# A change to a kernel

A Trainium2 kernel in raw Bass. Each change is traced through the code before it is run; then its result is given, and at the end why.

## The inputs

From the reference program:

~~~python
kernel_name = 'mk_gnn_resnorm_d2_gnn_r8_7e9587'
~~~

The reference program's inputs, by name, type and shape:

~~~text
x: float32 [12500, 96]
src: int32 [212500]
dst: int32 [212500]
edge_attr_96: float32 [212500, 96]
L0_gnn_W: float32 [96, 96]
L0_gnn_b: float32 [96]
L1_gnn_Wq: float32 [96, 96]
L1_gnn_bq: float32 [96]
L1_gnn_Wk: float32 [96, 96]
L1_gnn_bk: float32 [96]
L1_gnn_We: float32 [96, 96]
L1_gnn_be: float32 [96]
L1_gnn_Wv: float32 [96, 96]
L1_gnn_bv: float32 [96]
~~~

## The kernel

This version passes the check below. Parts that the changes do not touch are left out, as marked.

~~~python
from contextlib import ExitStack
import concourse.bass as bass
from concourse import mybir
from concourse.alu_op_type import AluOpType as ALU
FP32 = mybir.dt.float32
I32 = mybir.dt.int32
ACT = mybir.ActivationFunctionType
AX = mybir.AxisListType
DVE_ENGINE = mybir.EngineType.DVE
PE_ENGINE = mybir.EngineType.PE
POOL_ENGINE = mybir.EngineType.Pool
ACT_ENGINE = mybir.EngineType.Activation
SP_ENGINE = mybir.EngineType.SP
P = 128
NODES, EDGES, D, HEADS = 12500, 212500, 96, 8
HD = D // HEADS
NT = -(-NODES // P)
ET = -(-EDGES // P)
G = 4
NG = -(-ET // G)
TAIL_ROWS = -(-(EDGES - (ET - 1) * P) // 32) * 32
WIN = 64
CT = 4
CN = CT * P
FULL = -(-NT // CT) - 1
NC = FULL + min(2, NT - FULL * CT)
PER = -(-(CN * EDGES) // (NODES * G * P))
LAG = 4
RINGC = 4
RN = RINGC * CN
SW = RN + WIN
SLOTS = RINGC * CT
W0 = 2 * D
R0 = 8
R1 = 6
RO = 4
RE = 4
QA = 3
PACE = 3
XP = 7
XN = NT // XP
HV = HD + 1
W1 = HEADS * HV
KV = D + W1
TINY = 1e-37
LIMIT = 64.0
EPS_MSG, EPS_LN, EPS_Z, CLIP = 1e-7, 1e-5, 1e-6, 5.0
def tiles_of_group(g):
    return min(G, ET - g * G)
def first_tile(c):
    return c * CT if c <= FULL else NT - 1
def tiles_of_chunk(c):
    return min(CT, (NT if c == NC - 1 else NT - 1) - c * CT) if c <= FULL else 1
def last_group(c):
    if c < FULL:
        return min(PER * (c + 1) + (LAG if c < FULL - 1 else 0), NG - 1)
    return NG - 1 if c == NC - 1 else (NT - 1) * EDGES // (NODES * G)
WIDE = {"turn": 1, "copy": 2, "out": 3, "stats": 4, "root": 4, "norm": 6, "turn_x1": 7, "copy_x1": 7, "project": 8,
        "evict": 8, "turn1": 2, "quot1": 2, "stats1": 3, "norm1": 5, "root1": 5}
NEAR = {"turn": 0, "copy": 0, "out": 1, "stats": 2, "root": 1, "norm": 3, "turn_x1": 3, "copy_x1": 2, "project": 3,
        "evict": 3, "turn1": 1, "quot1": 1, "stats1": 2, "norm1": 3, "root1": 3}
def wraps(c):
    return 0 < c <= FULL and c % RINGC == 0
def stage(c, name):
    return last_group(c) + (WIDE if c < FULL - 1 else NEAR)[name]
def build(nc, x, src_pt, dst_pt, first, ids, edge_t, w0, wqkv, we, out):
    ctx = ExitStack()
    with ctx:
        def sb(name, shape, dt=FP32):
            return ctx.enter_context(nc.sbuf_tensor(name, shape, dt))
        def ps(name, shape, dt=FP32):
            return ctx.enter_context(nc.psum_tensor(name, shape, dt))
        def sem(name):
            return ctx.enter_context(nc.semaphore(name))
        query = nc.dram_tensor("query", (NT * P + P, D), FP32, kind="Internal").ap()
        key_value = nc.dram_tensor("key_value", (NT * P, KV), FP32, kind="Internal").ap()
        state0 = nc.dram_tensor("state0", (NT * P, 3 * D), FP32, kind="Internal").ap()
        state1 = nc.dram_tensor("state1", (NT * P, W1), FP32, kind="Internal").ap()
        projection = nc.dram_tensor("projection", (P, D), FP32, kind="Internal").ap()
        x1 = sb("x1", [P, NT, D])
        sums0 = sb("sums0", [P, SLOTS * W0])
        sums1 = sb("sums1", [W1, SW])
        rows = sb("rows", [P, R1, G, KV])
        src_i = sb("src_i", [P, NG * G], I32)
        rel = sb("rel", [P, NG, G])
        lane = sb("lane", [P, NG, G])
        base = sb("base", [P, NG], I32)
        slot = sb("slot", [1, NG], I32)
        halves = sb("halves", [1, NG, 2], I32)
        done_to = sb("done_to", [P, (NG // PER + 2) * PER], I32)
        ahead = sb("ahead", [P, NG])
        ex = sb("ex", [P, 2, G, 2 * D])
        onehot = sb("onehot", [P, RO, G, P])
        onehot_t = sb("onehot_t", [P, 2, 2, P])
        ea = sb("ea", [D + 1, RE, G, P])
        qw = sb("qw", [P, RE, 2 * D])
        prod = sb("prod", [P, 2, G, D])
        score = sb("score", [P, 2, G, HEADS])
        vals = sb("vals", [P, 2, G, W1])
        merged = sb("merged", [P, CT, D])
        mt = sb("mt", [D + 1, CN])
        x1t = sb("x1t", [D + 1, CN])
        qkv = sb("qkv", [P, 2, CT, D + KV])
        ys = sb("ys", [P, CT, D])
        outs = sb("outs", [P, 2, CT, D])
        bn = sb("bn", [P, CT, 6])
        mv = sb("mv", [P, CT, 2])
# ... lines 108 to 116 left out
        w0_sb = sb("w0_sb", [D + 1, D])
        wqkv_sb = sb("wqkv_sb", [D + 1, D + KV])
        we_sb = sb("we_sb", [D + 1, D])
        xmax = sb("xmax", [P, XP])
        both = sb("both", [P, 2])
        lim = sb("lim", [P, 4])
        top1 = sb("top1", [1, 4])
        gneg = sb("gneg", [P, 1])
        flag = sb("flag", [1, 1], I32)
        xr = rows[:, :, :, :].rearrange("p a b c -> p (a b c)")[:, 0:R0 * G * D].rearrange(
            "p (a b c) -> p a b c", b=G, c=D)
        dst_i = qkv[:, :, :, :].rearrange("p a b c -> p (a b c)")[:, 0:NG * G].bitcast(I32)
        line = qkv[0:1, :, :, :].rearrange("p a b c -> p (a b c)")
        e_ids = line[:, 0:2 * P].bitcast(I32)
        e_state, e_row, e_diff, e_query, e_proj, e_prod = (
            line[:, lo:hi] for lo, hi in ((3 * D, 6 * D), (6 * D, 6 * D + KV), (9 * D, 11 * D), (11 * D, 12 * D),
                                          (12 * D, 13 * D), (13 * D, 14 * D)))
        onehot1 = onehot[:, :, :, :].rearrange("p a b c -> p (a b c)")[:, 0:RO * G * WIN].rearrange(
            "p (a b c) -> p a b c", b=G, c=WIN)
        banks = ps("banks", [P, 8, 512])
        ps_sum0 = [banks[:, b, 0:W0] for b in range(2)]
        ps_lane = [banks[:, b, W0:W0 + P] for b in range(2)]
        ps_mt = banks[0:D, 2, :]
        ps_relu = [banks[:, 6 + b, 0:G * D].rearrange("p (a b) -> p a b", b=D) for b in range(2)]
        ps_y = banks[:, 2, 0:CT * D].rearrange("p (a b) -> p a b", b=D)
        ps_merged = banks[:, 3, 0:CT * D].rearrange("p (a b) -> p a b", b=D)
        ps_xt = banks[0:D, 3, :]
        ps_qkv = [banks[:, 4 + b, 0:D + KV] for b in range(2)]
        ps_misc = banks[:, 7, :]
        ps_e = [banks[:, b, 0:G * D] for b in range(2)]
        ps_q = [banks[:, 2 + b, 0:G * D] for b in range(2)]
        ps_t = banks[:, 4, 0:2 * P]
        ps_sum1 = [banks[0:W1, 5 + b, 0:WIN] for b in range(2)]
        ps_iota = [banks[:, 5 + b, WIN:2 * WIN] for b in range(2)]
        ps_exp = [banks[:, 5 + b, 2 * WIN:2 * WIN + G * HEADS].rearrange("p (a b) -> p a b", b=HEADS)
                  for b in range(2)]
        ps_z = banks[:, 7, 0:CT * W1].rearrange("p (a b) -> p a b", b=W1)
        s_src = [sem(f"s_src{b}") for b in range(2)]
        s_dst = sem("s_dst")
# ... lines 156 to 170 left out
        s_p = sem("s_p")
        s_oh = sem("s_oh")
        s_lane = sem("s_lane")
        s_sum = sem("s_sum")
        s_add = sem("s_add")
# ... lines 176 to 247 left out
        why = "first nodes of the groups are node numbers, and the ring's columns are below its length"
        def irregular(engine, kind):
            engine.wait_ge(s_flag, 1)
            return nc.values_load_multi_w_load_instructions(
                flag[0:1, 0:1], engines=[kind], min_val=0, max_val=1,
                skip_runtime_bounds_check_because="it is 0 or 1")[1][0]
        def group_values(kind, table, g, top):
            n = min(4, NG - g)
            return nc.values_load_multi_w_load_instructions(
                table[0:1, g:g + n], engines=[kind], min_val=0, max_val=top,
                skip_runtime_bounds_check_because=why)[1]
        def ring(c):
            return (first_tile(c) % SLOTS) * P
        def slots(c, n):
            lo = (first_tile(c) % SLOTS) * W0
            return sums0[:, lo:lo + n * W0].rearrange("p (k c) -> p k c", c=W0)
        block = ctx.enter_context(nc.Block())
        @block.sync
        def _(sp):
            def store_tables(c):
                b, n = c % 2, tiles_of_chunk(c)
                sp.wait_ge(s_ev, first_tile(c) + n)
                lo, hi = first_tile(c) * P, (first_tile(c) + n) * P
                sp.dma_start(key_value[lo:hi, :].rearrange("(k p) c -> p k c", p=P),
                             qkv[:, b, 0:n, D:D + KV]).then_inc(s_kvw[b], 16)
                sp.dma_start(query[lo:hi, :].rearrange("(k p) c -> p k c", p=P),
                             qkv[:, b, 0:n, 0:D]).then_inc(s_qrw[b], 16)
            def store_out(c):
                b, n = c % 2, tiles_of_chunk(c)
                sp.wait_ge(s_y2, c + 1)
                sp.dma_start(out[:, first_tile(c):first_tile(c) + n, :], outs[:, b, 0:n, :]).then_inc(s_out[b], 16)
            def tables_written():
                for b in range(2):
                    sp.wait_ge(s_kvw[b], 16 * ((NC + 1 - b) // 2))
                    sp.wait_ge(s_qrw[b], 16 * ((NC + 1 - b) // 2))
            sp.dma_start(src_i[:, 0:R0 * G], src_pt[:, 0:R0 * G]).then_inc(s_src[0], 16)
            sp.dma_start(dst_i[:, :], dst_pt).then_inc(s_dst, 16)
            sp.dma_start(base[:, :], first.to_broadcast([P, NG])).then_inc(s_dst, 16)
            sp.dma_start(src_i[:, R0 * G:NG * G], src_pt[:, R0 * G:NG * G]).then_inc(s_src[1], 16)
            for b in range(XP):
                sp.dma_start(x1[:, b * XN:(b + 1) * XN, :], x[b * XN * P:(b + 1) * XN * P, :].rearrange(
# ... lines 289 to 317 left out
            with sp.If(1 - irregular(sp, SP_ENGINE)):
                def load_edges(g):
                    r, n = g % RE, tiles_of_group(g)
                    if g >= RE:
                        sp.wait_ge(s_ee, g - RE + 1)
                    sp.dma_start(ea[0:D, r, 0:n, :], edge_t[g].rearrange("c (k e) -> c k e", e=P)[:, 0:n, :]
                                 ).then_inc(s_ea[r], 16)
                def load_queries(g, node):
                    r = g % RE
                    if g >= RE:
                        sp.wait_ge(s_qe, g - RE + 1)
                    for half in range(2):
                        sp.dma_start(qw[half * WIN:(half + 1) * WIN, r, half * D:(half + 1) * D],
                                     query[bass.ds(node, WIN), :]).then_inc(s_qw[r], 16)
                for g in range(RE):
                    load_edges(g)
# ... lines 334 to 352 left out
            with sp.If(irregular(sp, SP_ENGINE)):
                flat0 = state0.rearrange("(k p) c -> p k c", p=P)
                flat1 = state1.rearrange("(k p) c -> p k c", p=P)
                sp.dma_start(flat0, zeros[:, :].unsqueeze(1).to_broadcast([P, NT, 3 * D])).then_inc(s_prep, 16)
                sp.dma_start(flat1, zeros[:, 0:W1].unsqueeze(1).to_broadcast([P, NT, W1])).then_inc(s_prep, 16)
                sp.wait_ge(s_prep, 32)
                edge_by_edge([(e_row[:, 0:D], x, "src"), (e_state, state0, "dst")], s_eids, s_load, s_new,
# ... lines 360 to 368 left out
                def project(g, k):
                    sp.dma_start(ea[0:D, 0, 0, :], edge_t[bass.ds(g, 1)].rearrange("a c n -> (a c) n")
                                 [:, k * P:(k + 1) * P]).then_inc(s_tin1, 16)
                    sp.wait_ge(s_pcp, g * G + (k + 1))
                    sp.nop(nofuse=True)
                    sp.dma_start(projection, prod[:, 0, 0, :]).then_inc(s_pst, 16)
                    sp.wait_ge(s_pst, g * (16 * G) + 16 * (k + 1))
                    sp.nop(nofuse=True)
# ... lines 377 to 379 left out
                for c in range(NC):
# ... lines 381 to 383 left out
                    with nc.allow_non_contiguous_dma(reason="the ordered path turns its rows over"):
                        sp.dma_start(sums1[:, ring(c):ring(c) + n],
                                     state1[lo:lo + n, :].rearrange("n c -> c n")).then_inc(s_back1, 16)
                    store_out(c)
                sp.nop(nofuse=True)
# ... lines 389 to 391 left out
        def _(pool):
            pool.iota(iota_i[:, :], pattern=[[1, P]], base=0, channel_multiplier=0).then_inc(s_const, 1)
            pool.memset(ident[:, :], 1.0).then_inc(s_const, 1)
            pool.wait_ge(s_const, 2)
            pool.affine_select(out=ident[:, :], in_=ident[:, :], compare_op=ALU.is_equal, fill=0.0,
                               base=0, pattern=[[-1, P]], channel_multiplier=1).then_inc(s_const, 1)
            pool.iota(done_to[:, :], pattern=[[CN, NG // PER + 2], [0, PER]], base=-CN,
                      channel_multiplier=0).then_inc(s_const, 1)
            def gather_tile(g, u, r, to, table, s):
                n = TAIL_ROWS if g * G + u == ET - 1 else P
                pool.indirect_dma_start(
                    out=to[0:n, r, u, :], out_offset=None, in_=table,
                    in_offset=bass.IndirectOffsetOnAxis(ap=src_i[0:n, g * G + u:g * G + u + 1], axis=0)
                ).then_inc(s, 16)
            def gather(g, r, to, table, s):
                for u in range(tiles_of_group(g)):
                    gather_tile(g, u, r, to, table, s)
            pool.wait_ge(s_src[0], 16)
            for g in range(R0):
                gather(g, g, xr, x, s_row[g])
            pool.wait_ge(s_src[1], 16)
            with pool.If(1 - irregular(pool, POOL_ENGINE)):
                for g in range(R0, NG):
                    pool.wait_ge(s_sum, min(g - PACE, 2 * (g - R0)) + 1)
                    gather(g, g % R0, xr, x, s_row[g % R0])
                for b in range(2):
                    pool.wait_ge(s_kvw[b], 16 * ((NC + 1 - b) // 2))
                for g in range(NG):
                    if g < PACE:
                        gather(g, g % R1, rows, key_value, s_row1[g % R1])
                    else:
                        pool.wait_ge(s_sum1, g - PACE + 1)
                        gather_tile(g, 0, g % R1, rows, key_value, s_row1[g % R1])
                        marks = ((s_tr1, g - PACE + 3), (s_ee, g - PACE + 3), (s_qe, g - PACE + 3))
                        for u in range(1, tiles_of_group(g)):
                            s_mark, n_done = marks[u - 1]
                            pool.wait_ge(s_mark, n_done)
                            gather_tile(g, u, g % R1, rows, key_value, s_row1[g % R1])
                pool.nop(nofuse=True)
        @block.tensor
        def _(pe):
            pe.wait_ge(s_const, 4)
            pe.wait_ge(s_both, 2)
            for j in range(2):
                last = nc.tensor.transpose(ps_misc[0:1, j * P:(j + 1) * P], both[:, j:j + 1], ident[:, :])
            last.then_inc(s_flat, 1)
            pe.wait_ge(s_top, 1)
# ... lines 439 to 441 left out
            def turn_merged(c):
                pe.wait_ge(s_msg, c + 1)
                if c:
                    pe.wait_ge(s_yx, c)
                for u in range(tiles_of_chunk(c)):
                    last = nc.tensor.transpose(ps_mt[:, u * P:(u + 1) * P], merged[:, u, :], ident[:, :])
                last.then_inc(s_mtr, 1)
            def nodes_out(c):
                if c == 0:
                    pe.wait_ge(s_wi, 1)
                pe.wait_ge(s_mt, c + 1)
                for u in range(tiles_of_chunk(c)):
                    last = nc.tensor.matmul(ps_y[:, u, :], mt[:, u * P:(u + 1) * P], w0_sb[:, :], start=True, stop=True)
                last.then_inc(s_y, 1)
            def turn_nodes(c):
                pe.wait_ge(s_norm, c + 1)
                if c:
                    pe.wait_ge(s_x1t, c)
                for u in range(tiles_of_chunk(c)):
                    last = nc.tensor.transpose(ps_xt[:, u * P:(u + 1) * P], x1[:, first_tile(c) + u, :], ident[:, :])
                last.then_inc(s_xtr, 1)
            def project_nodes(c):
                pe.wait_ge(s_x1t, c + 1)
                for u in range(tiles_of_chunk(c)):
                    k = first_tile(c) + u
                    if k >= 2:
                        pe.wait_ge(s_ev, k - 1)
                    nc.tensor.matmul(ps_qkv[k % 2], x1t[:, u * P:(u + 1) * P], wqkv_sb[:, :],
                                     start=True, stop=True).then_inc(s_qkv, 1)
            def turn_sums(c, n_added):
                pe.wait_ge(s_add1, n_added)
                if wraps(c):
                    pe.wait_ge(s_fold1, c // RINGC)
                if c:
                    pe.wait_ge(s_quot, c)
                for u in range(tiles_of_chunk(c)):
                    lo = ring(c) + u * P
                    last = nc.tensor.transpose(ps_z[:, u, :], sums1[:, lo:lo + P], ident[0:W1, 0:W1])
                last.then_inc(s_z, 1)
            with pe.If(1 - irregular(pe, PE_ENGINE)):
                def sum_rows(g):
                    b, r, n = g % 2, g % RO, tiles_of_group(g)
                    pe.wait_ge(s_p, g + 1)
                    for u in range(n):
                        last = nc.tensor.matmul(ps_sum0[b], onehot[:, r, u, :], ex[:, b, u, :],
                                                start=u == 0, stop=u == n - 1)
                    last.then_inc(s_sum, 1)
                def node_stages(at):
                    for c in range(NC):
                        if stage(c, "turn") == at:
                            turn_merged(c)
                        if stage(c, "out") == at:
                            nodes_out(c)
                        if stage(c, "turn_x1") == at:
                            turn_nodes(c)
                        if stage(c, "project") == at:
                            project_nodes(c)
                for g in range(NG):
                    sum_rows(g)
                    node_stages(g - 1)
                for at in range(NG - 1, NG + 9):
                    node_stages(at)
                pe.wait_ge(s_add, NG)
                pe.wait_ge(s_norm, NC)
                pe.wait_ge(s_x1t, NC)
                pe.wait_ge(s_ev, NT)
                def edge_products(g):
                    b, r = g % 2, g % RE
                    pe.wait_ge(s_ea[r], 16 * (g // RE + 1))
                    for u in range(tiles_of_group(g)):
                        last = nc.tensor.matmul(ps_e[b][:, u * D:(u + 1) * D], ea[:, r, u, :], we_sb[:, :],
                                                start=True, stop=True)
                    last.then_inc(s_ee, 1)
                def query_rows(g):
                    b, r = g % 2, g % RE
                    pe.wait_ge(s_oht, g + 1)
                    pe.wait_ge(s_qw[r], 32 * (g // RE + 1))
                    for j in range(2):
                        last = nc.tensor.matmul(ps_q[b][:, 2 * j * D:2 * (j + 1) * D], onehot_t[:, b, j, :],
                                                qw[:, r, :], start=True, stop=True)
                    last.then_inc(s_qe, 1)
                def turn_onehot(g):
                    if g < 2:
                        pe.wait_ge(s_oh1, g + 1)
                    if g == 1:
                        pe.wait_ge(s_oht, g)
                    for j in range(2):
                        last = nc.tensor.transpose(
                            ps_t[:, j * P:(j + 1) * P],
                            onehot1[:, g % RO, 2 * j:2 * j + 2, :].rearrange("p a b -> p (a b)"), ident[:, :])
                    last.then_inc(s_tr1, 1)
                def sum_values(g):
                    b, n = g % 2, tiles_of_group(g)
                    pe.wait_ge(s_vals, g + 1)
                    for u in range(n):
                        last = nc.tensor.matmul(ps_sum1[b], vals[:, b, u, :], onehot1[:, g % RO, u, :],
                                                start=u == 0, stop=u == n - 1)
                    last.then_inc(s_sum1, 1)
# ... lines 540 to 572 left out
        def _(act):
            def copy_merged(c):
                n = tiles_of_chunk(c) * P
                act.wait_ge(s_mtr, c + 1)
                if c:
                    act.wait_ge(s_y, c)
                nc.scalar.copy(mt[0:D, 0:n], ps_mt[:, 0:n]).then_inc(s_mt, 1)
            def root(c):
                n = tiles_of_chunk(c)
                act.wait_ge(s_var, c + 1)
                if c:
                    act.wait_ge(s_norm, c)
                nc.scalar.activation(std[:, 0:n], inv[:, 0:n], ACT.Sqrt).then_inc(s_std, 1)
            def copy_turned(c):
                n = tiles_of_chunk(c) * P
                act.wait_ge(s_xtr, c + 1)
                if c:
                    act.wait_ge(s_qkv, first_tile(c))
                nc.scalar.copy(x1t[0:D, 0:n], ps_xt[:, 0:n]).then_inc(s_x1t, 1)
            def copy_projected(c, n):
                if c >= 2:
                    act.wait_ge(s_kvw[c % 2], 16 * (c // 2))
                    act.wait_ge(s_qrw[c % 2], 16 * (c // 2))
                for u in range(n):
                    k = first_tile(c) + u
                    act.wait_ge(s_qkv, k + 1)
                    nc.scalar.copy(qkv[:, c % 2, u, :], ps_qkv[k % 2]).then_inc(s_ev, 1)
            def root1(c):
                n = tiles_of_chunk(c)
                act.wait_ge(s_var1, c + 1)
                nc.scalar.activation(std[:, 0:n], inv[:, 0:n], ACT.Sqrt).then_inc(s_std1, 1)
            act.wait_ge(s_init, 1)
            nc.scalar.activation(warm[:, :], zeros[0:1, 0:1], ACT.Exp)
            with act.If(1 - irregular(act, ACT_ENGINE)):
                def relu_rows(g):
                    b, r, n = g % 2, g % R0, tiles_of_group(g)
                    act.wait_ge(s_row[r], 16 * G * (g // R0) + 16 * n)
                    if g >= 2:
                        act.wait_ge(s_sum, g - 1)
                    nc.scalar.activation(ps_relu[b][:, 0:n, :], xr[:, r, 0:n, :], ACT.Relu).then_inc(s_relu, 1)
                def exp_rows(g):
                    b, n = g % 2, tiles_of_group(g)
                    act.wait_ge(s_relu, g + 1)
                    nc.scalar.activation(ex[:, b, 0:n, 0:D], ps_relu[b][:, 0:n, :], ACT.Exp,
                                         bias=gneg[:, :]).then_inc(s_exp, 1)
                def node_stages(at):
                    for c in range(NC):
                        if stage(c, "copy") == at:
                            copy_merged(c)
                        if stage(c, "root") == at:
                            root(c)
                        if stage(c, "copy_x1") == at:
                            copy_turned(c)
                        if stage(c, "evict") == at:
                            copy_projected(c, tiles_of_chunk(c) - (c == NC - 1))
                act.wait_ge(s_gneg, 1)
                for g in range(NG):
                    relu_rows(g)
                    exp_rows(g)
                    node_stages(g - 2)
                for at in range(NG - 2, NG + 9):
                    node_stages(at)
                def copy_onehot(g):
                    act.wait_ge(s_tr1, g + 1)
                    nc.scalar.copy(onehot_t[:, g % 2, :, :].rearrange("p a b -> p (a b)"), ps_t).then_inc(s_oht, 1)
                def exp_scores(g):
                    b, n = g % 2, tiles_of_group(g)
                    act.wait_ge(s_clip, g + 1)
                    nc.scalar.activation(ps_exp[b][:, 0:n, :], score[:, b, 0:n, :], ACT.Exp).then_inc(s_exp1, 1)
                copy_onehot(0)
                copy_onehot(1)
                for g in range(NG):
                    exp_scores(g)
                    if g + 2 < NG:
                        copy_onehot(g + 2)
                    for c in range(NC):
# ... lines 649 to 654 left out
            with act.If(irregular(act, ACT_ENGINE)):
                with act.Fori(0, NG * G * P) as n:
                    act.wait_ge(s_diff, n + 1)
                    nc.scalar.activation(e_diff, e_diff, ACT.Exp).then_inc(s_eexp, 1)
                for c in range(NC):
                    copy_merged(c)
# ... lines 661 to 663 left out
                with act.Fori(0, NG * G) as t:
                    act.wait_ge(s_proj, t + 1)
                    nc.scalar.copy(prod[:, 0, 0, :], ps_e[0][:, 0:D]).then_inc(s_pcp, 1)
                    with act.Fori(0, P) as u:
                        act.wait_ge(s_clip1, t * P + u + 1)
                        nc.scalar.activation(e_prod[:, 0:HEADS], e_prod[:, 0:HEADS], ACT.Exp).then_inc(s_eexp1, 1)
                for c in range(NC):
                    root1(c)
                act.nop(nofuse=True)
        @block.vector
        def _(dve):
            chain = [0]
            def link(ins):
                chain[0] += 1
                ins.then_inc(s_dve, 1)
                dve.wait_ge(s_dve, chain[0])
            V = nc.vector
# ... lines 681 to 689 left out
            V.memset(both[:, :], 0.0)
            V.memset(onehot[:, :, :, :], 0.0).then_inc(s_init, 1)
            every = sums0[:, :].rearrange("p (k c) -> p k c", c=W0)
            V.memset(every[:, :, 0:D], TINY)
            V.memset(every[:, :, D:W0], 0.0).then_inc(s_zero, 1)
            V.memset(sums1[:, :], 0.0).then_inc(s_zero1, 1)
            dve.wait_ge(s_const, 4)
# ... lines 697 to 712 left out
            V.tensor_copy(lane[:, :, :], lane[:, :, :].bitcast(I32))
            V.tensor_scalar(halves[:, :, 1], base[0:1, :], 7, SLOTS - 1, ALU.arith_shift_right, ALU.bitwise_and)
            link(V.tensor_scalar(halves[:, :, 0], halves[:, :, 0], 7, SLOTS - 1, ALU.arith_shift_right,
                                 ALU.bitwise_and))
            V.tensor_scalar(halves[:, :, :], halves[:, :, :], W0, None, ALU.mult)
            V.tensor_reduce(lim[:, 0:1], rel[:, :, :], AX.XY, ALU.max)
            V.tensor_reduce(lim[:, 1:2], rel[:, :, :], AX.XY, ALU.min)
            V.tensor_reduce(lim[:, 2:3], ahead[:, :], AX.X, ALU.max)
            link(V.tensor_reduce(lim[:, 3:4], ahead[:, :], AX.X, ALU.min))
            V.tensor_scalar(lim[:, 0:1], lim[:, 0:1], float(WIN - 1), None, ALU.is_gt)
            V.tensor_scalar(lim[:, 1:2], lim[:, 1:2], 0.0, None, ALU.is_lt)
            V.tensor_scalar(lim[:, 2:3], lim[:, 2:3], float(RN - WIN - CN), None, ALU.is_gt)
            link(V.tensor_scalar(lim[:, 3:4], lim[:, 3:4], 0.0, None, ALU.is_lt))
            dve.wait_ge(s_init, 1)
            V.tensor_reduce(both[:, 1:2], lim[:, :], AX.X, ALU.max).then_inc(s_both, 1)
            def make_onehot0(g):
                n = tiles_of_group(g)
                V.tensor_tensor(onehot[:, g % RO, 0:n, :], ps_lane[(g + 1) % 2].unsqueeze(1).to_broadcast([P, n, P]),
                                lane[:, g, 0:n].unsqueeze(2).to_broadcast([P, n, P]), ALU.is_equal).then_inc(s_oh, 1)
            def make_onehot1(g):
                n = tiles_of_group(g)
                V.tensor_tensor(onehot1[:, g % RO, 0:n, :], ps_iota[g % 2].unsqueeze(1).to_broadcast([P, n, WIN]),
                                rel[:, g, 0:n].unsqueeze(2).to_broadcast([P, n, WIN]), ALU.is_equal).then_inc(s_oh1, 1)
            for b in range(XP):
                dve.wait_ge(s_x[b], 16)
                last = V.tensor_reduce(xmax[:, b:b + 1], x1[:, b * XN:(b + 1) * XN, :], AX.XY, ALU.max)
            link(last)
            V.tensor_reduce(both[:, 0:1], xmax[:, :], AX.X, ALU.max).then_inc(s_both, 1)
            dve.wait_ge(s_flat, 1)
            link(V.tensor_reduce(top1[:, 0:2], ps_misc[0:1, 0:2 * P].rearrange("p (a b) -> p a b", b=P), AX.X, ALU.max))
            V.tensor_scalar(top1[:, 2:3], top1[:, 0:1], 0.0, -1.0, ALU.max, ALU.mult).then_inc(s_top, 1)
            link(V.tensor_scalar(top1[:, 3:4], top1[:, 0:1], LIMIT, None, ALU.is_gt))
            V.tensor_tensor(flag[:, :], top1[:, 3:4], top1[:, 1:2], ALU.max).then_inc(s_flag, 1)
            dve.wait_ge(s_spread, 1)
            V.tensor_copy(gneg[:, :], ps_misc[:, 2 * P:2 * P + 1]).then_inc(s_gneg, 1)
            def scale_weights():
                dve.wait_ge(s_w, 64)
                V.tensor_scalar(wqkv_sb[:, 0:D], wqkv_sb[:, 0:D], float(HD) ** -0.5, None, ALU.mult).then_inc(s_wi, 1)
            def messages(c):
                n = tiles_of_chunk(c)
# ... lines 753 to 759 left out
                dve.wait_ge(s_ma, 2 * c + 1)
                V.tensor_tensor(held, held, weighted, ALU.mult).then_inc(s_ma, 1)
                dve.wait_ge(s_ma, 2 * c + 2)
                V.tensor_tensor(to, held, x1[:, first_tile(c):first_tile(c) + n, :], ALU.add).then_inc(s_msg, 1)
                if first_tile(c) + SLOTS < NT:
                    V.memset(total, TINY)
                    V.memset(weighted, 0.0).then_inc(s_zero, 1)
            def node_stats(c):
                n = tiles_of_chunk(c)
                dve.wait_ge(s_y, c + 1)
                if c:
                    dve.wait_ge(s_norm, c)
                V.tensor_tensor(ys[:, 0:n, :], ps_y[:, 0:n, :], x1[:, first_tile(c):first_tile(c) + n, :], ALU.add).then_inc(s_yx, 1)
                dve.wait_ge(s_yx, c + 1)
                for u in range(n):
# ... lines 775 to 780 left out
                dve.wait_ge(s_ag, c + 1)
                V.tensor_scalar(inv[:, 0:n], mv[:, 0:n, 1], EPS_LN, None, ALU.add).then_inc(s_ve, 1)
                dve.wait_ge(s_ve, c + 1)
                V.reciprocal(inv[:, 0:n], inv[:, 0:n]).then_inc(s_var, 1)
            def node_norm(c):
                dve.wait_ge(s_std, c + 1)
                for u in range(tiles_of_chunk(c)):
                    last = V.tensor_scalar(x1[:, first_tile(c) + u, :], ys[:, u, :], mv[:, u, 0:1], std[:, u:u + 1],
                                           ALU.subtract, ALU.mult)
                last.then_inc(s_norm, 1)
            def quotients(c):
# ... lines 792 to 796 left out
                z = ps_z[:, 0:n, :].rearrange("p k (h e) -> p k h e", e=HV)
                V.tensor_scalar(zr[:, 0:n, :], z[:, :, :, HD], EPS_Z, None, ALU.add).then_inc(s_zr, 1)
                dve.wait_ge(s_zr, 2 * c + 1)
                V.reciprocal(zr[:, 0:n, :], zr[:, 0:n, :]).then_inc(s_zr, 1)
                dve.wait_ge(s_zr, 2 * c + 2)
                V.tensor_tensor(ys[:, 0:n, :].rearrange("p k (h d) -> p k h d", d=HD),
                                z[:, :, :, 0:HD],
                                zr[:, 0:n, :].unsqueeze(3).to_broadcast([P, n, HEADS, HD]), ALU.mult).then_inc(s_quot, 1)
                dve.wait_ge(s_quot, c + 1)
                V.tensor_tensor(ys[:, 0:n, :], ys[:, 0:n, :], x1[:, first_tile(c):first_tile(c) + n, :], ALU.add).then_inc(s_res, 1)
            def out_stats(c):
                n = tiles_of_chunk(c)
# ... lines 809 to 816 left out
                dve.wait_ge(s_ag1, c + 1)
                V.tensor_scalar(inv[:, 0:n], mv[:, 0:n, 1], EPS_LN, None, ALU.add).then_inc(s_ve1, 1)
                dve.wait_ge(s_ve1, c + 1)
                V.reciprocal(inv[:, 0:n], inv[:, 0:n]).then_inc(s_var1, 1)
            def out_norm(c):
                dve.wait_ge(s_std1, c + 1)
                if c >= 2:
                    dve.wait_ge(s_out[c % 2], 16 * (c // 2))
                for u in range(tiles_of_chunk(c)):
                    last = V.tensor_scalar(outs[:, c % 2, u, :], ys[:, u, :], mv[:, u, 0:1], std[:, u:u + 1],
                                           ALU.subtract, ALU.mult)
                last.then_inc(s_y2, 1)
            with dve.If(1 - irregular(dve, DVE_ENGINE)):
                def weigh_rows(g):
                    b, n = g % 2, tiles_of_group(g)
                    dve.wait_ge(s_exp, g + 1)
                    V.scalar_tensor_tensor(out=ex[:, b, 0:n, D:2 * D], in0=ps_relu[b][:, 0:n, :], scalar=EPS_MSG,
                                           in1=ex[:, b, 0:n, 0:D], op0=ALU.add, op1=ALU.mult).then_inc(s_p, 1)
                def add_rows(g, low, high):
                    dve.wait_ge(s_sum, g + 1)
                    if g:
                        dve.wait_ge(s_add, g)
                    else:
                        dve.wait_ge(s_zero, 1)
                    acc = sums0[0:WIN, bass.ds(low, W0)]
                    V.tensor_tensor(acc, acc, ps_sum0[g % 2][0:WIN, :], ALU.add)
                    acc = sums0[WIN:P, bass.ds(high, W0)]
                    V.tensor_tensor(acc, acc, ps_sum0[g % 2][WIN:P, :], ALU.add).then_inc(s_add, 1)
                def copy_projected_end():
                    c, u, k = NC - 1, tiles_of_chunk(NC - 1) - 1, NT - 1
                    if c >= 2:
                        dve.wait_ge(s_kvw[c % 2], 16 * (c // 2))
                        dve.wait_ge(s_qrw[c % 2], 16 * (c // 2))
                    dve.wait_ge(s_qkv, k + 1)
                    V.tensor_copy(qkv[:, c % 2, u, :], ps_qkv[k % 2]).then_inc(s_ev, 1)
                def node_stages(at):
                    for c in range(NC):
                        if last_group(c) == at:
                            dve.wait_ge(s_add, at + 1)
                            messages(c)
                        if stage(c, "stats") == at:
                            node_stats(c)
                        if stage(c, "norm") == at:
                            node_norm(c)
                for b in range(2):
                    V.tensor_copy(ps_lane[b], iota_w[:, :]).then_inc(s_lane, 1)
                dve.wait_ge(s_lane, 2)
                make_onehot0(0)
                make_onehot0(1)
                for g in range(NG + 1):
                    if g < NG:
                        weigh_rows(g)
                    if g == R0:
                        scale_weights()
                    if g:
                        if (g - 1) % 2 == 0:
                            m = 2 * min(2, NG - g + 1)
                            ats = nc.values_load_multi_w_load_instructions(
                                halves[0:1, g - 1:g - 1 + m // 2, :].rearrange("p a b -> p (a b)"),
                                engines=[DVE_ENGINE], min_val=0, max_val=(SLOTS - 1) * W0,
                                skip_runtime_bounds_check_because=why)[1]
                        k = 2 * ((g - 1) % 2)
                        add_rows(g - 1, ats[k], ats[k + 1])
                    if g + 2 < NG:
                        make_onehot0(g + 2)
                    if g:
                        node_stages(g - 1)
                for at in range(NG, NG + 7):
                    node_stages(at)
                copy_projected_end()
                def key_products(g):
                    b, r, n = g % 2, g % R1, tiles_of_group(g)
                    dve.wait_ge(s_row1[r], 16 * G * (g // R1) + 16 * n)
                    dve.wait_ge(s_qe, g + 1)
                    V.tensor_tensor(prod[:, b, 0:n, :], rows[:, r, 0:n, 0:D],
                                    ps_q[b][:, 0:n * D].rearrange("p (a b) -> p a b", b=D), ALU.mult).then_inc(s_pk, 1)
                def weigh_values(g):
                    b, r, n = g % 2, g % R1, tiles_of_group(g)
                    dve.wait_ge(s_exp1, g + 1)
                    V.tensor_tensor(vals[:, b, 0:n, :].rearrange("p a (h e) -> p a h e", e=HV),
                                    rows[:, r, 0:n, D:KV].rearrange("p a (h e) -> p a h e", e=HV),
                                    ps_exp[b][:, 0:n, :].unsqueeze(3).to_broadcast([P, n, HEADS, HV]),
                                    ALU.mult).then_inc(s_vals, 1)
                def edge_scores(g):
                    b, n = g % 2, tiles_of_group(g)
                    dve.wait_ge(s_pk, g + 1)
                    V.tensor_tensor(prod[:, b, 0:n, :], prod[:, b, 0:n, :],
                                    ps_e[b][:, 0:n * D].rearrange("p (a b) -> p a b", b=D), ALU.mult).then_inc(s_pe, 1)
                def add_values(g, at):
                    dve.wait_ge(s_sum1, g + 1)
                    if g:
                        dve.wait_ge(s_add1, g)
                    else:
                        dve.wait_ge(s_zero1, 1)
                    acc = sums1[:, bass.ds(at, WIN)]
                    V.tensor_tensor(acc, acc, ps_sum1[g % 2], ALU.add).then_inc(s_add1, 1)
                def head_sums(g):
                    b, n = g % 2, tiles_of_group(g)
                    dve.wait_ge(s_pe, g + 1)
                    V.tensor_reduce(score[:, b, 0:n, :], prod[:, b, 0:n, :].rearrange("p a (h d) -> p a h d", d=HD),
                                    AX.X, ALU.add).then_inc(s_red, 1)
                def clip_scores(g):
                    b, n = g % 2, tiles_of_group(g)
                    dve.wait_ge(s_red, g + 1)
                    V.tensor_scalar(score[:, b, 0:n, :], score[:, b, 0:n, :], -CLIP, CLIP, ALU.max,
                                    ALU.min).then_inc(s_clip, 1)
                def fold_ring1(c):
                    dve.wait_ge(s_add1, last_group(c) + 1)
                    link(V.tensor_tensor(sums1[:, 0:WIN], sums1[:, 0:WIN], sums1[:, RN:SW], ALU.add))
                    V.memset(sums1[:, RN:SW], 0.0).then_inc(s_fold1, 1)
                def out_stages(at):
                    for c in range(NC):
                        if last_group(c) == at and wraps(c):
                            fold_ring1(c)
                        if stage(c, "quot1") == at:
                            quotients(c)
                        if stage(c, "stats1") == at:
                            out_stats(c)
                        if stage(c, "norm1") == at:
                            out_norm(c)
                dve.wait_ge(s_sum, NG)
                dve.wait_ge(s_norm, NC)
                dve.wait_ge(s_ev, NT)
                for b in range(2):
                    V.tensor_copy(ps_iota[b], iota_w[:, 0:WIN]).then_inc(s_iota, 1)
                dve.wait_ge(s_iota, 2)
                make_onehot1(0)
# ... lines 944 to 962 left out
            with dve.If(irregular(dve, DVE_ENGINE)):
# ... lines 964 to 966 left out
                with dve.Fori(0, NG * G * P) as n:
                    dve.wait_ge(s_load, n * 32 + 32)
                    V.tensor_scalar(m, m, 0.0, EPS_MSG, ALU.max, ALU.add).then_inc(s_one, 1)
                    dve.wait_ge(s_one, n * 5 + 1)
                    V.tensor_tensor(e_prod, top, m, ALU.max).then_inc(s_one, 1)
# ... lines 972 to 978 left out
                    V.tensor_tensor(weighted, weighted, e_diff[:, 0:D], ALU.mult)
                    V.tensor_tensor(m, m, e_diff[:, D:2 * D], ALU.mult).then_inc(s_one, 1)
                    dve.wait_ge(s_one, n * 5 + 4)
                    V.tensor_tensor(weight, weight, e_diff[:, D:2 * D], ALU.add).then_inc(s_one, 1)
                    V.tensor_tensor(weighted, weighted, m, ALU.add).then_inc(s_new, 1)
                    dve.wait_ge(s_one, n * 5 + 5)
                for c in range(NC):
# ... lines 986 to 994 left out
                with dve.Fori(0, NG * G * P) as n:
                    dve.wait_ge(s_load1, n * 64 + 64)
                    V.tensor_tensor(e_query, e_query, e_row[:, 0:D], ALU.mult).then_inc(s_one1, 1)
                    dve.wait_ge(s_one1, n * 4 + 1)
                    V.tensor_tensor(e_query, e_query, e_proj, ALU.mult).then_inc(s_one1, 1)
                    dve.wait_ge(s_one1, n * 4 + 2)
                    V.tensor_reduce(e_score, e_query.rearrange("p (h d) -> p h d", d=HD), AX.X, ALU.add).then_inc(s_one1, 1)
                    dve.wait_ge(s_one1, n * 4 + 3)
                    V.tensor_scalar(e_score, e_score, -CLIP, CLIP, ALU.max, ALU.min).then_inc(s_clip1, 1)
                    dve.wait_ge(s_eexp1, n + 1)
                    V.tensor_tensor(e_row[:, D:KV].rearrange("p (h e) -> p h e", e=HV),
                                    e_row[:, D:KV].rearrange("p (h e) -> p h e", e=HV),
                                    e_score.unsqueeze(2).to_broadcast([1, HEADS, HV]), ALU.mult).then_inc(s_one1, 1)
                    dve.wait_ge(s_one1, n * 4 + 4)
                    V.tensor_tensor(e_state[:, 0:W1], e_state[:, 0:W1], e_row[:, D:KV], ALU.add).then_inc(s_new1, 1)
                for c in range(NC):
                    if wraps(c):
# ... lines 1012 to 1016 left out
def kernel(x, src, dst, edge_attr_96, L0_gnn_W, L0_gnn_b, L1_gnn_Wq, L1_gnn_bq, L1_gnn_Wk, L1_gnn_bk,
# ... lines 1018 to 1042 left out
    aps = [nc.dram_tensor(k, v.shape, mybir.dt.from_np(v.dtype), kind="ExternalInput").ap()
           for k, v in arrays.items()]
    out = nc.dram_tensor("out", (P, NT, D), FP32, kind="ExternalOutput").ap()
# ... lines 1046 to 1049 left out
~~~

## The check

Each version is built for the chip and then run in the instruction-level simulator with its race detector on. The run must end, and the outputs must be finite and agree with the reference within bounds. A version can fail by a data race, a semaphore race, a deadlock, NaN or inf, wrong values, a read of memory that it has not written, or a refusal by the build. The simulator fills memory that was never written with NaN and refuses most reads of bytes that still belong to an earlier tile. The race detector takes semaphore waits and drains, with what follows from them, as order. Queue order serves between TensorE's matmuls and transposes, except in the row-tile case below; on another engine it does not order a compute instruction's write after an earlier compute instruction's read, whatever the distance. It also counts as data races, when nothing orders them, two engines on one PSUM bank and 32-partition quadrant, reads included; two matmuls from different row tiles of one tiling mode into one bank and quadrant; and two Pool instructions in which different Q7 cores both read or both write the same 16 partitions, the cores being counted from each operand's start partition. A wait on an engine's compute instruction covers its earlier compute instructions. Most reads of SBUF or PSUM bytes last written under another tensor's name are refused, padding included.

## Change 1, to the kernel above

~~~diff
--- before.py
+++ after.py
@@ -37,6 +37,9 @@
 RE = 4
 QA = 3
 PACE = 3
+RX = 4
+BACK = 2
+PACE0 = 5
 XP = 7
 XN = NT // XP
 HV = HD + 1
@@ -89,7 +92,7 @@
         halves = sb("halves", [1, NG, 2], I32)
         done_to = sb("done_to", [P, (NG // PER + 2) * PER], I32)
         ahead = sb("ahead", [P, NG])
-        ex = sb("ex", [P, 2, G, 2 * D])
+        ex = sb("ex", [P, RX, G, 2 * D])
         onehot = sb("onehot", [P, RO, G, P])
         onehot_t = sb("onehot_t", [P, 2, 2, P])
         ea = sb("ea", [D + 1, RE, G, P])
@@ -412,7 +415,7 @@
             pool.wait_ge(s_src[1], 16)
             with pool.If(1 - irregular(pool, POOL_ENGINE)):
                 for g in range(R0, NG):
-                    pool.wait_ge(s_sum, min(g - PACE, 2 * (g - R0)) + 1)
+                    pool.wait_ge(s_sum, min(g - PACE0, 2 * (g - R0)) + 1)
                     gather(g, g % R0, xr, x, s_row[g % R0])
                 for b in range(2):
                     pool.wait_ge(s_kvw[b], 16 * ((NC + 1 - b) // 2))
@@ -483,7 +486,7 @@
                     b, r, n = g % 2, g % RO, tiles_of_group(g)
                     pe.wait_ge(s_p, g + 1)
                     for u in range(n):
-                        last = nc.tensor.matmul(ps_sum0[b], onehot[:, r, u, :], ex[:, b, u, :],
+                        last = nc.tensor.matmul(ps_sum0[b], onehot[:, r, u, :], ex[:, g % RX, u, :],
                                                 start=u == 0, stop=u == n - 1)
                     last.then_inc(s_sum, 1)
                 def node_stages(at):
@@ -498,8 +501,8 @@
                             project_nodes(c)
                 for g in range(NG):
                     sum_rows(g)
-                    node_stages(g - 1)
-                for at in range(NG - 1, NG + 9):
+                    node_stages(g - BACK)
+                for at in range(NG - BACK, NG + 9):
                     node_stages(at)
                 pe.wait_ge(s_add, NG)
                 pe.wait_ge(s_norm, NC)
@@ -608,12 +611,14 @@
                     b, r, n = g % 2, g % R0, tiles_of_group(g)
                     act.wait_ge(s_row[r], 16 * G * (g // R0) + 16 * n)
                     if g >= 2:
-                        act.wait_ge(s_sum, g - 1)
+                        act.wait_ge(s_p, g - 1)
                     nc.scalar.activation(ps_relu[b][:, 0:n, :], xr[:, r, 0:n, :], ACT.Relu).then_inc(s_relu, 1)
                 def exp_rows(g):
                     b, n = g % 2, tiles_of_group(g)
                     act.wait_ge(s_relu, g + 1)
-                    nc.scalar.activation(ex[:, b, 0:n, 0:D], ps_relu[b][:, 0:n, :], ACT.Exp,
+                    if g >= RX:
+                        act.wait_ge(s_sum, g - RX + 1)
+                    nc.scalar.activation(ex[:, g % RX, 0:n, 0:D], ps_relu[b][:, 0:n, :], ACT.Exp,
                                          bias=gneg[:, :]).then_inc(s_exp, 1)
                 def node_stages(at):
                     for c in range(NC):
@@ -629,8 +634,8 @@
                 for g in range(NG):
                     relu_rows(g)
                     exp_rows(g)
-                    node_stages(g - 2)
-                for at in range(NG - 2, NG + 9):
+                    node_stages(g - BACK - 1)
+                for at in range(NG - BACK - 1, NG + 9):
                     node_stages(at)
                 def copy_onehot(g):
                     act.wait_ge(s_tr1, g + 1)
@@ -830,8 +835,8 @@
                 def weigh_rows(g):
                     b, n = g % 2, tiles_of_group(g)
                     dve.wait_ge(s_exp, g + 1)
-                    V.scalar_tensor_tensor(out=ex[:, b, 0:n, D:2 * D], in0=ps_relu[b][:, 0:n, :], scalar=EPS_MSG,
-                                           in1=ex[:, b, 0:n, 0:D], op0=ALU.add, op1=ALU.mult).then_inc(s_p, 1)
+                    V.scalar_tensor_tensor(out=ex[:, g % RX, 0:n, D:2 * D], in0=ps_relu[b][:, 0:n, :], scalar=EPS_MSG,
+                                           in1=ex[:, g % RX, 0:n, 0:D], op0=ALU.add, op1=ALU.mult).then_inc(s_p, 1)
                 def add_rows(g, low, high):
                     dve.wait_ge(s_sum, g + 1)
                     if g:
@@ -862,25 +867,25 @@
                     V.tensor_copy(ps_lane[b], iota_w[:, :]).then_inc(s_lane, 1)
                 dve.wait_ge(s_lane, 2)
                 make_onehot0(0)
-                make_onehot0(1)
-                for g in range(NG + 1):
+                for g in range(NG + BACK):
+                    h = g - BACK
+                    if h >= 0:
+                        if h % 2 == 0:
+                            m = min(2, NG - h)
+                            ats = nc.values_load_multi_w_load_instructions(
+                                halves[0:1, h:h + m, :].rearrange("p a b -> p (a b)"),
+                                engines=[DVE_ENGINE], min_val=0, max_val=(SLOTS - 1) * W0,
+                                skip_runtime_bounds_check_because=why)[1]
+                        k = 2 * (h % 2)
+                        add_rows(h, ats[k], ats[k + 1])
+                    if g + 1 < NG:
+                        make_onehot0(g + 1)
                     if g < NG:
                         weigh_rows(g)
                     if g == R0:
                         scale_weights()
-                    if g:
-                        if (g - 1) % 2 == 0:
-                            m = 2 * min(2, NG - g + 1)
-                            ats = nc.values_load_multi_w_load_instructions(
-                                halves[0:1, g - 1:g - 1 + m // 2, :].rearrange("p a b -> p (a b)"),
-                                engines=[DVE_ENGINE], min_val=0, max_val=(SLOTS - 1) * W0,
-                                skip_runtime_bounds_check_because=why)[1]
-                        k = 2 * ((g - 1) % 2)
-                        add_rows(g - 1, ats[k], ats[k + 1])
-                    if g + 2 < NG:
-                        make_onehot0(g + 2)
-                    if g:
-                        node_stages(g - 1)
+                    if h >= 0:
+                        node_stages(h)
                 for at in range(NG, NG + 7):
                     node_stages(at)
                 copy_projected_end()
~~~

### Trace

1. Hunks in order.
- Constants RX=4, BACK=2, PACE0=5.
- `ex` goes from 2 to 4 slots.
- Pool: the gather wait on `s_sum` uses PACE0 (`xr` slots g%8, `s_row`).
- PE: `sum_rows` reads `ex[:, g % RX]`. Node stages run at g-2, with the tail from NG-2.
- ACT: `relu_rows` waits on `s_p` instead of `s_sum` (banks 6/7). `exp_rows` gains an `s_sum` wait and writes slot g%4. Stages run at g-3, with the tail from NG-3.
- DVE: `weigh_rows` uses slot g%4. The loop runs to NG+2, with `add_rows(g-2)`, `make_onehot0(g+1)`, `weigh_rows(g)`, then `node_stages(g-2)` (banks 0/1, `onehot` slots, `halves`).

2. Constants: NT=98, ET=1661, NG=416, PER=17, FULL=24, NC=26. For space, `ex` becomes 4*4*192*4 = 12288 B, which is 6144 more. The large printed tensors are x1 37632, rows 19200, sums0 12288, sums1 8448, src_i/rel/lane 19968, qkv 9472, onehot 8192 and ea 8192. With the rest, the printed tensors come to about 170000 B. The nine left-out lines would have to hold tens of KiB to reach the roughly 208 KiB usable, and the visible names from there (zeros, ident, iota, std, inv) are small. Space closes.

3. Is an `ex` slot overwritten early? `exp_rows(g)` writes slot g%4, last read by `sum_rows(g-4)`. The line `act.wait_ge(s_sum, g - RX + 1)` asks for g-3, which is the increment of `sum_rows(g-4)`. At g=4 it asks for 1, and at g=415 it asks for 412. `weigh_rows(g)` writes the other half after `s_exp` g+1, so it inherits that order. Its own earlier read, `weigh_rows(g-4)`, precedes `s_sum` through PE's `s_p` wait. All three users index g%4.

4. Is `ps_relu` safe with the `s_sum` wait removed? `relu_rows(g)` waits for `s_p` g-1, the increment of `weigh_rows(g-2)`, the last reader of bank 6+g%2. `exp_rows(g-2)` also read that bank, but `weigh_rows(g-2)` waited for `s_exp` g-1. While ACT works on bank 6+g%2, DVE can only be in `weigh_rows(g-1)`, on the other bank. PE does not touch `ps_relu`. The removed wait also protected `ex`, and step 3 replaces that.

5. Are banks 0/1 contended? In DVE trip g, `add_rows(g-2)` reads bank g%2 after `s_sum` g-1. `make_onehot0(g+1)` reads `ps_lane[(g+2)%2]`, also bank g%2. PE may be in `sum_rows(g-1)`, bank (g-1)%2. The next PE write to bank g%2 is `sum_rows(g)`, gated by `s_p` g+1, which comes from `weigh_rows(g)` later in the same trip and covers both reads.
- g=0: `make_onehot0(1)` reads bank 0 before `weigh_rows(0)` permits `sum_rows(0)`.
- g=1: `make_onehot0(2)` reads bank 1 while `sum_rows(0)` writes bank 0.
- g=100: reads bank 0, while PE may write bank 1 for group 99.
- g=416 and 417: only `add_rows(414)` (bank 0) and `add_rows(415)` (bank 1) remain.

`start=True` clears bits and not data, so `ps_lane` values stay.

6. `onehot` ring: `make_onehot0(g+1)` writes slot (g+1)%4, last read by `sum_rows(g-3)`, needing `s_sum` g-2. The trip has already waited for g-1. At g=3 slot 0 is rewritten with `s_sum` at 2 or more. Is the operand ready for PE? `onehot` g is made in trip g-1, before `weigh_rows(g)` gives `s_p` g+1. Group 0 is made before the loop and 415 in trip 414.

7. Pool: `gather(g)` refills slot g%8, read by `relu_rows(g-8)`. The waits are g=8: 1, g=9: 3, g=10: 5, g=11: 7, then g-4. At g=8, `sum_rows(0)` being done implies relu 0. At g=200, `s_sum` 196 implies relu 195, beyond the needed 192. The chain is PE after `s_p`, DVE after `s_exp`, ACT after `s_relu`. `s_row[r]` gets new increments only after `relu_rows(g-8)` passed its wait. For a cycle, g=11 needs `sum_rows(6)`, already gathered, and g=13 needs 9, whose gather needs only 3. No cycle.

8. Basic loop liveness: DVE trip g needs `s_sum` g-1 and `s_exp` g+1. ACT needs `s_p` g-1 and `s_sum` g-3. PE needs `s_p` g+1. Every need points to an earlier group or an earlier stage of the same group.

9. WIDE chunk with last group L (for c=0, L=21).
- messages: DVE trip L+2, after `add_rows(L)`. Its `s_add` wait at+1 is met by that trip.
- turn: PE after `sum_rows(L+3)`. copy: ACT after exp L+5. out: PE after sum L+5. stats: DVE trip L+6.
- root: ACT after exp L+7. norm: DVE trip L+8. turn_x1: PE after sum L+9. copy_x1: ACT after exp L+10.
- project: PE after sum L+10. evict: ACT after exp L+11.

Can project block ACT from evicting? ACT needs `s_p` L+10 and `s_sum` L+8 to reach evict, both already given. DVE trip L+12 needs only `sum_rows(L+10)`, which precedes project. No cycle.

10. NEAR chunk c=23, L=408.
- turn: PE after sum 410. copy: ACT after exp 411. out: PE after sum 411. stats: DVE trip 412, after weigh 412.
- root: ACT after exp 412. norm: trip 413, after weigh 413. turn_x1 and project: PE after sum 413. copy_x1: ACT after exp 413. evict: ACT after exp 414, needing `s_p` 413 and `s_sum` 411.

PE waits in `project_nodes` for `s_ev`. ACT can reach evict without any later sum. This closes.

11. Last chunks: c=24 has L=412 and c=25 has L=415. PE covers at up to 413 in the loop and 414 onward in the tail, ACT up to 412 then 413 onward, and DVE up to 415 then 416 onward, so nothing is skipped or repeated. At 415, DVE does norm(24) then messages(25), while PE does turn_x1(24), project(24), turn(25). `out(24)` sits at 413 after `sum_rows(415)`, so stats(24) in trip 416 is reachable.

12. Bank 3 is shared by `ps_merged` and `ps_xt`. Can messages(24) in trip 414 meet `copy_turned(23)`? `weigh_rows(414)` waited for `s_exp` 415, which covers ACT's copy made after exp 413. For messages(25) next to turn_nodes(24), the deciding lines of `messages` are left out; both lie at 415 on their engines before and after the change, so their mutual order is not moved. Bank 2 has explicit waits `s_yx`, `s_mt` and `s_y`; banks 4/5 have `s_ev` and `s_qkv`.

13. Does removing the `weigh_rows` between messages and the next `add_rows` expose `sums0`? messages(c) clears its own four tiles. Later groups add to later tiles, and those slots return only 16 tiles on, dozens of groups later. The sequence add(L), messages, add(L+1) is kept. The exact waits inside `messages` are left out.

14. Registers: at even h, m=2 (NG even) loads four values; k=0 and 2 select low/high for h and h+1. `halves` is older than several linked waits. For h=415, the values come from the load at 414.

15. Phase change: Pool's second phase waits on both `s_kvw` totals, which follow all evictions and thus all relu and exp work. PE waits `s_add` NG before reusing banks 0/1. DVE waits `s_sum` NG before rewriting `onehot` through `onehot1`. `scale_weights` at g=8 still precedes the first project.

16. Weighing: no fault was found. The riskiest new access is `relu_rows(g)` on banks 6/7, two groups ahead of the sums, closed by `act.wait_ge(s_p, g - 1)`. Its companion `ex` write is closed by `act.wait_ge(s_sum, g - RX + 1)`. The remaining risk lies in the left-out parts of `messages` and `node_stats`. The forecast is that this version passes.

Verdict before the run: it passes the check (chance of passing: 90 in 100).

### Result

The version passed the check. It also gave the right result on a Trainium2 chip.

## Why change 1 passed

A near version failed with a data race:

~~~text
PsumBankConflict: PSUM bank conflict (core 0): DVE READ(banks) and the earlier PE WRITE(banks) both use PSUM bank 0, partitions 0-31, and nothing orders them: the earlier instruction is PE instruction #7 and engine DVE is only synchronized with PE instructions through #3.
Prior Instruction I-17806 :  PE Matmult out=[dt.float32@banks_set:[[4096, 128], [1, 192]]] in=[dt.float32@ex_set+576:[[3072, 128], [1, 192]], dt.float32@onehot_set+384:[[2048, 128], [1, 128]]] start_tensor_calc=False stop_tensor_calc=True tile_size=(128, 128) tile_position=(0, 0)  update:S[s_sum]++1
[cut]
~~~

From that version to this one (the hunks that bear on the fault; 4 others are left out):

~~~diff
--- before.py
+++ after.py
@@ -733,5 +733,5 @@
             def make_onehot0(g):
                 n = tiles_of_group(g)
-                V.tensor_tensor(onehot[:, g % RO, 0:n, :], ps_lane[int(g % RX == 1)].unsqueeze(1).to_broadcast([P, n, P]),
+                V.tensor_tensor(onehot[:, g % RO, 0:n, :], ps_lane[(g + 1) % 2].unsqueeze(1).to_broadcast([P, n, P]),
                                 lane[:, g, 0:n].unsqueeze(2).to_broadcast([P, n, P]), ALU.is_equal).then_inc(s_oh, 1)
             def make_onehot1(g):
@@ -869,8 +869,4 @@
                 make_onehot0(0)
                 for g in range(NG + BACK):
-                    if g < NG:
-                        weigh_rows(g)
-                    if g == R0:
-                        scale_weights()
                     h = g - BACK
                     if h >= 0:
@@ -885,4 +881,8 @@
                     if g + 1 < NG:
                         make_onehot0(g + 1)
+                    if g < NG:
+                        weigh_rows(g)
+                    if g == R0:
+                        scale_weights()
                     if h >= 0:
                         node_stages(h)
~~~

The easiest place to break is banks 0 and 1. They hold both `ps_sum0`, which PE writes, and `ps_lane`, which DVE reads in `make_onehot0`. The message shows the rule: PE and DVE accesses to one bank and the same partitions need an order. The Trainium skill's PSUM page adds that such a pair collides even at different columns.

The near version used `ps_lane[int(g % RX == 1)]` and ran `weigh_rows(g)` before `make_onehot0(g + 1)`. In trip 1, `make_onehot0(2)` reads bank 0 with no `s_sum` wait before it, while `s_p` has already released `sum_rows(0)` into bank 0. The reported write, `ex_set+576` and `onehot_set+384`, is u=3 of slot 0. PE #7 is likely the last matmul of group 0, and the reader is likely `make_onehot0(2)`, which the message does not name.

In the passing version `ps_lane[(g + 1) % 2]` sends that read to bank 1. The next write there, `sum_rows(1)`, waits `s_p` 2, which `weigh_rows(1)` raises after the read. In general, trip g touches bank g%2 only after `s_sum` g-1 (from g=2) and before its own `weigh_rows(g)` releases `sum_rows(g)`. Both the index and the order are needed. With the old order, `make_onehot0(1)` would read bank 0 after `weigh_rows(0)` had released `sum_rows(0)` (not run).

The trace in hindsight. The forecast was right. Step 5 decided it, and covered the near version's danger with trips 0 and 1.

False details, none changing the outcome:
- Step 7: "g=13 needs 9, whose gather needs only 3". It needs `s_sum` 9, which is `sum_rows(8)`, whose gather waits for 1.
- Step 9: "DVE trip L+12 needs only `sum_rows(L+10)`". Its `weigh_rows(L+12)` also waits `s_exp` L+13, which ACT gives after evict; still no cycle.
- Step 16: "two groups ahead of the sums". `s_p` g-1 implies only `s_sum` g-3, so `sum_rows(g-3)` may be unfinished.

Steps 12 and 13 leaned on the left-out part of `messages`, and step 2 on left-out allocations. The check's pass settles these for the checker; the separate chip run gave right values.

To carry over. When a software pipeline is deepened or its loop reordered, check for each PSUM bank shared by a matmul output and a constant that the constant's read comes before the increment releasing the next matmul into that bank, and after the previous one's wait. Run the first trips by hand, where the steady-state wait is still absent.
